# A change to a kernel

A Trainium2 kernel in Tile for eight cores. Each change is traced through the code before it is run; then its result is given, and at the end why.

## The inputs

From the reference program:

~~~python
kernel_name = 'mk_decoder_postln_d1_seqx_r8_0d24fe'
~~~

The reference program's inputs, by name, type and shape, before any split over the cores:

~~~text
x: bfloat16 [16, 100, 128]
ctx_1024: bfloat16 [16, 1444, 128]
L0_attn_Wh: bfloat16 [128, 128]
L0_attn_bh: bfloat16 [128]
L0_attn_Wq: bfloat16 [128, 128]
L0_attn_bq: bfloat16 [128]
L0_attn_Wk: bfloat16 [128, 128]
L0_attn_bk: bfloat16 [128]
L0_attn_Wv: bfloat16 [128, 128]
L0_attn_bv: bfloat16 [128]
L0_attn_beta: bfloat16 [128]
L0_attn_ln_w: bfloat16 [128]
L0_attn_ln_b: bfloat16 [128]
L0_attn_Wo: bfloat16 [128, 128]
L0_attn_bo: bfloat16 [128]
L0_xattn_qln_g: bfloat16 [128]
L0_xattn_qln_b: bfloat16 [128]
L0_xattn_kvln_g: bfloat16 [128]
L0_xattn_kvln_b: bfloat16 [128]
L0_xattn_Wq: bfloat16 [128, 128]
L0_xattn_Wk: bfloat16 [128, 128]
L0_xattn_Wv: bfloat16 [128, 128]
L0_xattn_Wg: bfloat16 [128, 128]
L0_xattn_bg: bfloat16 [128]
L0_xattn_Wo: bfloat16 [128, 128]
L0_ffn_Wr: bfloat16 [128, 8]
L0_ffn_Wg: bfloat16 [8, 128, 512]
L0_ffn_Wu: bfloat16 [8, 128, 512]
L0_ffn_Wd: bfloat16 [8, 512, 128]
~~~

## The kernel

This version passes the check below.

~~~python
import math
import numpy as np
import ml_dtypes
import concourse.tile as tile
from concourse import bass, mybir
N_CORES = 8
NB = 2
NQ = 100
C = 128
NH = 16
KEYS = 1444
NT = 11
REM = KEYS - NT * 128
NE = 8
HID = 512
EPS = 1e-5
HALF = 8 * NQ
DEPTH_SCALE = 1.0 / math.sqrt(12)
F32 = mybir.dt.float32
BF16 = mybir.dt.bfloat16
ALU = mybir.AluOpType
ACT = mybir.ActivationFunctionType
C_ID = 0
C_M144 = 128
C_HM = C_M144 + 144
C_END = C_HM + 4
def _consts():
    a = np.zeros((128, C_END), np.float32)
    a[:, C_ID:C_ID + 128] = np.eye(128)
    j = np.arange(128)
    a[:, C_M144:C_M144 + 128] = (j[:, None] % NH) == (j[None, :] % NH)
    a[:, C_M144 + 128:C_M144 + 144] = (j[:, None] % NH) == np.arange(NH)[None, :]
    for i in range(4):
        a[:, C_HM + i] = ((j % 32) // 8) == i
    return a.astype(ml_dtypes.bfloat16)
def input_shard_spec():
    ax = ("core_a", "core_b", "hbm")
    return {"x": (ax, None, None), "ctx_1024": (ax, None, None)}
def kernel(tc, ins, outs):
    nc = tc.nc
    x, ctx, out = ins["x"], ins["ctx_1024"], outs[0]
    V, S, G, T = nc.vector, nc.scalar, nc.gpsimd, nc.tensor
    consts_d = nc.inline_tensor(_consts())
    from contextlib import ExitStack
    with ExitStack() as es:
        cp = es.enter_context(tc.sbuf_pool(name="cp", bufs=1))
        wk = es.enter_context(tc.sbuf_pool(name="wk", bufs=2))
        pp = es.enter_context(tc.sbuf_pool(name="pp", bufs=4))
        ps = es.enter_context(tc.psum_pool(name="ps", bufs=2))
        def row(name):
            return ins[name][:].unsqueeze(0)
        def col(name):
            return ins[name][:].unsqueeze(1)
        xs = cp.tile([NQ, NB, C], BF16, name="xs")
        nc.sync.dma_start(out=xs[:], in_=x[:, :, :].rearrange("b n c -> n b c"))
        cst = cp.tile([128, C_END], BF16, name="cst")
        S.dma_start(out=cst[:], in_=consts_d[:])
        ident = cst[:, C_ID:C_ID + 128]
        m144 = cst[:, C_M144:C_M144 + 144]
        hmask = cst[:, C_HM:C_HM + 4]
        brow = cp.tile([1, 7, 128], BF16, name="brow")
        BK, BQ, BV, BH, BETA, BO, BG = range(7)
        for i, nm in ((BK, "attn_bk"), (BV, "attn_bv"), (BQ, "attn_bq"), (BH, "attn_bh"), (BETA, "attn_beta")):
            G.dma_start(out=brow[:, i, :], in_=row("L0_" + nm))
        wkvh = cp.tile([128, 3, 128], BF16, name="wkvh")
        wq = cp.tile([128, 128], BF16, name="wq")
        xw = cp.tile([128, 5, 128], BF16, name="xw")
        XQ, XK, XV, XG, XO = range(5)
        cx = cp.tile([128, 23, C], BF16, name="cx")
        wo = cp.tile([128, 128], BF16, name="wo")
        lnw_b = cp.tile([NQ, 128], BF16, name="lnw_b")
        lnb_b = cp.tile([NQ, 128], BF16, name="lnb_b")
        lncol = cp.tile([128, 4], BF16, name="lncol")
        def load_ctx(b, t0, n, eng):
            s0 = 12 * b + t0
            eng.dma_start(out=cx[:, s0:s0 + n, :],
                          in_=ctx[b, 128 * t0:128 * (t0 + n), :].rearrange("(p t) d -> p t d", t=n))
        V.memset(cx[:, 11, :], 0.0)
        nc.sync.dma_start(out=wkvh[:, 0, :], in_=ins["L0_attn_Wk"][:, :])
        nc.sync.dma_start(out=wkvh[:, 1, :], in_=ins["L0_attn_Wv"][:, :])
        nc.sync.dma_start(out=wq[:], in_=ins["L0_attn_Wq"][:, :])
        load_ctx(0, 0, 4, nc.sync)
        nc.sync.dma_start(out=wkvh[:, 2, :], in_=ins["L0_attn_Wh"][:, :])
        nc.sync.dma_start(out=lnw_b[:], in_=ins["L0_attn_ln_w"][:].partition_broadcast(NQ))
        nc.sync.dma_start(out=lnb_b[:], in_=ins["L0_attn_ln_b"][:].partition_broadcast(NQ))
        nc.sync.dma_start(out=xw[:, XK, :], in_=ins["L0_xattn_Wk"][:, :])
        nc.sync.dma_start(out=wo[:], in_=ins["L0_attn_Wo"][:, :])
        nc.sync.dma_start(out=xw[:, XQ, :], in_=ins["L0_xattn_Wq"][:, :])
        nc.sync.dma_start(out=xw[:, XV, :], in_=ins["L0_xattn_Wv"][:, :])
        G.dma_start(out=brow[:, BO, :], in_=row("L0_attn_bo"))
        for i, nm in enumerate(["kvln_g", "kvln_b", "qln_g", "qln_b"]):
            G.dma_start(out=lncol[:, i:i + 1], in_=col("L0_xattn_" + nm))
        G.dma_start(out=brow[:, BG, :], in_=row("L0_xattn_bg"))
        load_ctx(0, 4, 7, nc.sync)
        nc.sync.dma_start(out=xw[:, XG, :], in_=ins["L0_xattn_Wg"][:, :])
        nc.sync.dma_start(out=xw[:, XO, :], in_=ins["L0_xattn_Wo"][:, :])
        nc.sync.dma_start(out=cx[0:REM, 11, :], in_=ctx[0, 128 * NT:KEYS, :])
        nc.sync.dma_start(out=cx[64:64 + REM, 11, :], in_=ctx[1, 128 * NT:KEYS, :])
        load_ctx(1, 0, 11, nc.sync)
        wr = cp.tile([128, NE], BF16, name="wr")
        nc.sync.dma_start(out=wr[:], in_=ins["L0_ffn_Wr"][:, :])
        wg = cp.tile([128, NE, HID], BF16, name="wg")
        wu = cp.tile([128, NE, HID], BF16, name="wu")
        wd = cp.tile([128, NE, HID], BF16, name="wd")
        for h in range(2):
            e = slice(4 * h, 4 * h + 4)
            nc.sync.dma_start(out=wg[:, e, :], in_=ins["L0_ffn_Wg"][e].rearrange("e c h -> c e h"))
            nc.sync.dma_start(out=wu[:, e, :], in_=ins["L0_ffn_Wu"][e].rearrange("e c h -> c e h"))
            nc.sync.dma_start(out=wd[:, e, :].rearrange("p e (t c) -> p e t c", t=4),
                              in_=ins["L0_ffn_Wd"][e].rearrange("e (p t) c -> p e t c", t=4))
        ones = cp.tile([1, 2 * NQ], BF16, name="ones")
        V.memset(ones[:], 1.0)
        vo = cp.tile([NQ, NB, 144], BF16, name="vo")
        V.memset(vo[:, :, 128:144], 1.0)
        tw = cp.tile([1, 4], F32, name="tw")
        S.activation(tw[:, 0:1], ones[:, 0:1], ACT.Sigmoid)
        vext = cp.tile([128, 24, NH, 9], BF16, name="vext")
        V.memset(vext[:, 0:11, :, 8], 1.0)
        V.memset(vext[:, 12:23, :, 8], 1.0)
        for s_, k0 in ((11, 0), (23, 64)):
            G.memset(vext[:, s_, :, :], 0.0)
            G.memset(vext[k0:k0 + REM, s_, :, 8], 1.0)
        xhT = cp.tile([128, 23, 128], BF16, name="xhT")
        neghalf = cp.tile([128, 4], F32, name="neghalf")
        V.memset(neghalf[:], -0.5)
        epsc = cp.tile([128, 2], F32, name="epsc")
        V.memset(epsc[:, 0:1], EPS)
        V.memset(epsc[:, 1:2], EPS * EPS / (1.0 + EPS))
        Pb = [cp.tile([128, HALF + 28], BF16, name="P%d" % i) for i in range(4)]
        for i in range(4):
            G.memset(Pb[i][:, HALF:HALF + 28], 0.0)
        def psm(nm="mm", shape=(128, 512), dt=F32):
            return ps.tile(list(shape), dt, name=nm, tag="mm", bufs=2)
        def psp(nm="pp", shape=(128, 512), dt=F32):
            return ps.tile(list(shape), dt, name=nm, tag="pp", bufs=1)
        def pss():
            return ps.tile([128, 2, 512], F32, name="ss", tag="ss")
        def bn(src, nm):
            st = wk.tile([NQ, 6], F32, name="st" + nm)
            mv = wk.tile([NQ, 2], F32, name="mv" + nm)
            V.bn_stats(st[:], src)
            V.bn_aggr(mv[:], st[:])
            return mv
        def rsqrt(dst, var, eps):
            p, n = var.shape[0], var.shape[1]
            ve = wk.tile([128, 4], F32, name="ve")
            G.tensor_scalar_add(ve[0:p, 0:n], var, eps)
            G.tensor_tensor(out=dst, in0=ve[0:p, 0:n], in1=neghalf[0:p, 0:n], op=ALU.pow)
        xT = cp.tile([128, NB, NQ], BF16, name="xT")
        ks = cp.tile([NQ, NB, 128], BF16, name="ks")
        qT = cp.tile([128, NB, NQ], BF16, name="qT")
        hw = cp.tile([NQ, NB, 128], F32, name="hw")
        hb = cp.tile([NQ, NB, 128], F32, name="hb")
        hmf = cp.tile([128, 4], F32, name="hmf")
        wkm = cp.tile([128, 4, 128], BF16, name="wkm")
        A = cp.tile([128, 4, 512], BF16, name="A")
        wT = cp.tile([128, 3, 128], BF16, name="wT")
        lnf = cp.tile([128, 4], F32, name="lnf")
        Us = [[cp.tile([128, 400], BF16, name="U%d%d" % (b, g)) for g in range(4)] for b in range(NB)]
        x1s = [cp.tile([NQ, 128], F32, name="x1_%d" % b) for b in range(NB)]
        gates = [cp.tile([NQ, 128], F32, name="gate%d" % b) for b in range(NB)]
        x2s = [cp.tile([NQ, 128], F32, name="x2_%d" % b) for b in range(NB)]
        x2bs = [cp.tile([NQ, 128], BF16, name="x2b_%d" % b) for b in range(NB)]
        x2Ts = [cp.tile([128, NQ], BF16, name="x2T_%d" % b) for b in range(NB)]
        xcs = [cp.tile([128, NE, NQ], BF16, name="xc_%d" % b) for b in range(NB)]
        D = {}
        def phase_a(b):
            xb = xs[:, b, :]
            p2 = psm()
            T.matmul(p2[:, 0:144], lhsT=ks[:, b, :], rhs=vo[:, b, :], start=True, stop=True)
            M = wk.tile([128, 144], BF16, name="M")
            V.tensor_mul(M[:], p2[:, 0:144], m144)
            yield "kv"
            p3 = psm()
            T.matmul(p3[0:NQ, 0:144], lhsT=qT[:, b, :], rhs=M[:], start=True, stop=True)
            yield "num"
            r = wk.tile([NQ, 16], F32, name="rden")
            V.reciprocal(r[:], p3[0:NQ, 128:144])
            at = wk.tile([NQ, 128], F32, name="at")
            V.tensor_mul(at[:].rearrange("p (m h) -> p m h", h=NH),
                         p3[0:NQ, 0:128].rearrange("p (m h) -> p m h", h=NH),
                         r[:].unsqueeze(1).to_broadcast([NQ, 8, NH]))
            mv = bn(at[:], "a")
            rs = wk.tile([NQ, 1], F32, name="rsa")
            rsqrt(rs[:], mv[:, 1:2], EPS)
            yield "stat"
            if b:
                yield
            V.scalar_tensor_tensor(at[:], in0=at[:], scalar=mv[:, 0:1], in1=hw[:, b, :],
                                   op0=ALU.subtract, op1=ALU.mult)
            yield "stt"
            gt = wk.tile([NQ, 128], BF16, name="gt")
            V.scalar_tensor_tensor(gt[:], in0=at[:], scalar=rs[:], in1=hb[:, b, :], op0=ALU.mult, op1=ALU.add)
            yield "gt"
            p4 = psm()
            T.matmul(p4[0:NQ, 0:128], lhsT=ones[:, 0:NQ], rhs=brow[:, BO, :], start=True, stop=False)
            pg = psm("gTp", (128, NQ), BF16)
            T.transpose(pg[:], gt[:], ident[0:NQ, 0:NQ])
            yield "T"
            gT = wk.tile([128, NQ], BF16, name="gT")
            V.tensor_copy(gT[:], pg[:])
            yield "gT"
            T.matmul(p4[0:NQ, 0:128], lhsT=gT[:], rhs=wo[:], start=False, stop=True)
            yield "wo"
            y = wk.tile([NQ, 128], F32, name="ya")
            V.scalar_tensor_tensor(y[:], in0=p4[0:NQ, 0:128], scalar=0.0, in1=xb, op0=ALU.max, op1=ALU.add)
            yield from phase_a2(b, y)
        def phase_a2(b, y):
            mv = bn(y[:], "b")
            r2 = wk.tile([NQ, 2], F32, name="r2")
            rsqrt(r2[:, 0:1], mv[:, 1:2], EPS * EPS / (1.0 + EPS))
            rsqrt(r2[:, 1:2], mv[:, 1:2], EPS)
            yield "stat2"
            if b:
                yield
            z = wk.tile([NQ, 128], BF16, name="z")
            V.tensor_scalar(z[:], y[:], mv[:, 0:1], r2[:, 0:1], op0=ALU.subtract, op1=ALU.mult)
            yield "z"
            pz = psm("zTp", (128, NQ), BF16)
            T.transpose(pz[:], z[:], ident[0:NQ, 0:NQ])
            yield "zT"
            qn = wk.tile([128, NQ], BF16, name="qn")
            V.tensor_scalar(qn[:], pz[:], lnf[:, 2:3], lnf[:, 3:4], op0=ALU.mult, op1=ALU.add)
            D["a", b] = (y, mv, r2, qn)
            yield "qn"
        def make_u(b):
            qn = D["a", b][3]
            ups = []
            for g in range(4):
                up = psm()[:] if g < 2 or b else pss()[:, 0, :] if g == 2 else psp()[:]
                for i in range(4):
                    T.matmul(up[:, NQ * i:NQ * i + NQ], lhsT=A[:, g, 128 * i:128 * i + 128], rhs=qn[:],
                             start=True, stop=True)
                if b == 0 and g % 2 == 0:
                    S.copy(out=Us[b][g][:], in_=up[:, 0:400])
                else:
                    V.tensor_copy(Us[b][g][:], up[:, 0:400])
                yield
        def phase_b(b):
            y, mv, r2, qn = D["a", b]
            V.tensor_scalar(x1s[b][:], y[:], mv[:, 0:1], r2[:, 1:2], op0=ALU.subtract, op1=ALU.mult)
            p6 = psm()
            T.matmul(p6[0:NQ, 0:128], lhsT=ones[:, 0:NQ], rhs=brow[:, BG, :], start=True, stop=False)
            T.matmul(p6[0:NQ, 0:128], lhsT=qn[:], rhs=wT[:, 1, :], start=False, stop=True)
            yield
            yield
            S.activation(gates[b][:], p6[0:NQ, 0:128], ACT.Tanh, scale=0.5)
            G.tensor_scalar(gates[b][:], gates[b][:], 1.0, 0.5, op0=ALU.add, op1=ALU.mult)
            yield
        groups = {0: (0, 2), 6: (2, 2), 1: (4, 4), 2: (8, 4), 3: (12, 4), 4: (16, 4), 5: (20, 3)}
        def pbn(gi, t):
            t0, n = groups[gi]
            if t == 0:
                D["p", gi] = (wk.tile([128, 4, 6], F32, name="cst6"), wk.tile([128, 4, 2], F32, name="cmv", bufs=3),
                              wk.tile([128, 4], F32, name="crs", bufs=3))
            if t < n:
                V.bn_stats(D["p", gi][0][:, t, :], cx[:, t0 + t, :])
        def paggr(gi):
            t0, n = groups[gi]
            st, mv, rs = D["p", gi]
            for t in range(n):
                V.bn_aggr(mv[:, t, :], st[:, t, :])
            rsqrt(rs[:, 0:n], mv[:, 0:n, 1], EPS)
        def pnorm(gi, ts, eng):
            t0, n = groups[gi]
            st, mv, rs = D["p", gi]
            if ("xh", gi) not in D:
                D["xh", gi] = wk.tile([128, 4, 128], BF16, name="xh")
            xh = D["xh", gi]
            for t in ts:
                if t < n:
                    eng.tensor_scalar(xh[:, t, :], cx[:, t0 + t, :], mv[:, t, 0:1], rs[:, t:t + 1],
                                      op0=ALU.subtract, op1=ALU.mult)
        def ptrans(gi):
            t0, n = groups[gi]
            pt = psp("xhTp", (128, 4, 128), BF16)
            for t in range(n):
                T.transpose(pt[:, t, :], D["xh", gi][:, t, :], ident)
                if t == n - 1:
                    V.tensor_scalar(xhT[:, t0:t0 + n, :], pt[:, 0:n, :], lnf[:, 0:1], lnf[:, 1:2],
                                    op0=ALU.mult, op1=ALU.add)
                    if gi == 2:
                        V.memset(xhT[:, 11, REM:64], 0.0)
                        V.memset(xhT[:, 11, 64 + REM:128], 0.0)
                yield
        def vproj(gi):
            t0, n = groups[gi]
            pv = psp()
            for t in range(n):
                T.matmul(pv[:, 128 * t:128 * t + 128], lhsT=xhT[:, t0 + t, :], rhs=wT[:, 0, :], start=True, stop=True)
                if t < n - 1:
                    yield
            m = 3 if gi == 2 else n
            V.tensor_copy(vext[:, t0:t0 + m, :, 0:8],
                          pv[:, 0:128 * m].rearrange("p (t h e) -> p t h e", h=NH, e=8))
            if gi == 2:
                for s_, k0 in ((11, 0), (23, 64)):
                    V.tensor_copy(vext[k0:k0 + REM, s_, :, 0:8],
                                  pv[k0:k0 + REM, 384:512].rearrange("p (h e) -> p h e", e=8))
            yield
        SC = 1.0 / math.sqrt(8.0)
        def score(k, slot, half, parts):
            P = Pb[k % 4]
            sp = pss()
            for g2 in range(2):
                for (b, k0, kn) in parts:
                    T.matmul(sp[k0:k0 + kn, g2, 0:400], lhsT=xhT[:, slot, k0:k0 + kn],
                             rhs=Us[b][2 * half + g2][:], start=True, stop=True, tile_position=(0, k0))
            S.activation(P[:, 0:HALF].rearrange("p (g c) -> p g c", g=2), sp[:, :, 0:400], ACT.Exp, scale=SC)
        def apply(k, slot, half, parts):
            P = Pb[k % 4]
            for (b, k0, kn) in parts:
                vs = 23 if k0 else slot
                for h in range(8):
                    hh = 8 * half + h
                    T.matmul(acc[:, b, 9 * hh:9 * hh + 9], lhsT=P[:, NQ * h:NQ * h + 128],
                             rhs=vext[:, vs, hh, :], start=(k == 0 and h == 0),
                             stop=(slot == (11 if b == 0 else 22)), skip_group_check=True)
        def layernorm(y, dsts):
            mv = bn(y, "c")
            rs = wk.tile([NQ, 1], F32, name="rsc")
            rsqrt(rs[:], mv[:, 1:2], EPS)
            yield 2
            for d in dsts:
                V.tensor_scalar(d, y, mv[:, 0:1], rs[:], op0=ALU.subtract, op1=ALU.mult)
        def post_attn(b):
            ac = wk.tile([NQ, 144], F32, name="ac")
            V.tensor_copy(ac[:], acc[0:NQ, b, :])
            t9 = ac[:].rearrange("q (h e) -> q h e", e=9)
            r = wk.tile([NQ, NH], F32, name="rx")
            V.reciprocal(r[:], t9[:, :, 8])
            yg = wk.tile([NQ, NH, 8], F32, name="yg")
            V.tensor_mul(yg[:], t9[:, :, 0:8], r[:].unsqueeze(2).to_broadcast([NQ, NH, 8]))
            yb = wk.tile([NQ, 128], BF16, name="yb")
            V.tensor_mul(yb[:], yg[:].rearrange("q h e -> q (h e)"), gates[b][:])
            yield 1
            py = psm("yTp", (128, NQ), BF16)
            T.transpose(py[:], yb[:], ident[0:NQ, 0:NQ])
            yield 0
            yT = wk.tile([128, NQ], BF16, name="yT")
            V.tensor_copy(yT[:], py[:])
            yield 1
            po = psm()
            T.matmul(po[0:NQ, 0:128], lhsT=yT[:], rhs=wT[:, 2, :], start=True, stop=True)
            yield 0
            y = wk.tile([NQ, 128], F32, name="yx")
            V.tensor_add(y[:], po[0:NQ, 0:128], x1s[b][:])
            yield from layernorm(y[:], [x2bs[b][:], x2s[b][:]])
            yield 1
        def route(b):
            px = psm("x2Tp", (128, NQ), BF16)
            T.transpose(px[:], x2bs[b][:], ident[0:NQ, 0:NQ])
            yield 0
            V.tensor_copy(x2Ts[b][:], px[:])
            yield 1
            pr = psm()
            T.matmul(pr[0:NQ, 0:NE], lhsT=x2Ts[b][:], rhs=wr[:], start=True, stop=True)
            yield 0
            mx = wk.tile([NQ, 8], F32, name="mx")
            V.max(mx[:], pr[0:NQ, 0:NE])
            nm = wk.tile([NQ, 1], F32, name="nmx")
            V.tensor_scalar(nm[:], mx[:, 0:1], mx[:, 1:2], -0.5, op0=ALU.add, op1=ALU.mult)
            mk = wk.tile([NQ, NE], F32, name="mk")
            V.tensor_scalar(mk[:], pr[0:NQ, 0:NE], mx[:, 1:2], 0.5 * DEPTH_SCALE, op0=ALU.is_ge, op1=ALU.mult)
            yield 1
            th = wk.tile([NQ, NE], F32, name="th")
            S.activation(th[:], pr[0:NQ, 0:NE], ACT.Tanh, bias=nm[:])
            yield 1
            cw = wk.tile([NQ, NE], BF16, name="cw")
            V.scalar_tensor_tensor(cw[:], in0=th[:], scalar=1.0, in1=mk[:], op0=ALU.add, op1=ALU.mult)
            dg = wk.tile([NQ, NE, NQ], BF16, name="dg")
            for k in range(2):
                V.tensor_mul(dg[:, 4 * k:4 * k + 4, :], ident[0:NQ, 0:NQ].unsqueeze(1).to_broadcast([NQ, 4, NQ]),
                             cw[:, 4 * k:4 * k + 4].unsqueeze(2).to_broadcast([NQ, 4, NQ]))
                yield 1
                pc = psm()
                T.matmul(pc[:, 0:400], lhsT=x2bs[b][:], rhs=dg[:, 4 * k:4 * k + 4, :].rearrange("q e n -> q (e n)"),
                         start=True, stop=True)
                yield 0
                dst = xcs[b][:, 4 * k:4 * k + 4, :].rearrange("c e n -> c (e n)")
                if b == 1:
                    S.copy(out=dst, in_=pc[:, 0:400])
                else:
                    V.tensor_copy(dst, pc[:, 0:400])
                yield 1
        def lagged(g):
            for lag in g:
                for _ in range((lag or 0) + 1):
                    yield
        mine = [cp.tile([NQ, C], BF16, name="mine%d" % b) for b in range(NB)]
        class Ffn:
            def __init__(self, b, po):
                self.b, self.po, self.ps, self.h = b, po, {}, {}
            def g(self, e, slot=None):
                if slot is None:
                    t = pss()
                    slot = (t[:, 0, :], t[:, 1, :])
                self.ps[e] = slot
                for t in range(4):
                    T.matmul(slot[0][:, NQ * t:NQ * t + NQ], lhsT=wg[:, e, t::4], rhs=x2Ts[self.b][:],
                             start=True, stop=True)
            def u(self, e):
                for t in range(4):
                    T.matmul(self.ps[e][1][:, NQ * t:NQ * t + NQ], lhsT=wu[:, e, t::4], rhs=xcs[self.b][:, e, :],
                             start=True, stop=True)
            def gu(self, e, slot=None):
                self.g(e, slot)
                self.u(e)
            def silu(self, e):
                self.s = wk.tile([128, 400], BF16, name="sg", bufs=4)
                S.activation(self.s[:], self.ps[e][0][:, 0:400], ACT.Silu)
                self.h[e] = self.s
            def mul(self, e):
                hh = wk.tile([128, 400], BF16, name="hh", bufs=4)
                V.tensor_mul(hh[:], self.h[e][:], self.ps[e][1][:, 0:400])
                self.h[e] = hh
            def mul_pool(self, e):
                ub = wk.tile([128, 400], BF16, name="ub", bufs=3)
                S.copy(out=ub[:], in_=self.ps[e][1][:, 0:400])
                hh = wk.tile([128, 400], BF16, name="hh", bufs=4)
                G.tensor_mul(hh[:], self.h[e][:], ub[:])
                self.h[e] = hh
            def down(self, e):
                for t in range(4):
                    T.matmul(self.po[0:NQ, 0:128], lhsT=self.h[e][:, NQ * t:NQ * t + NQ],
                             rhs=wd[:, e, 128 * t:128 * t + 128],
                             start=(e == 0 and t == 0), stop=(e == NE - 1 and t == 3))
            def finish(self):
                y = wk.tile([NQ, 128], F32, name="yf")
                V.tensor_add(y[:], self.po[0:NQ, 0:128], x2s[self.b][:])
                yield from layernorm(y[:], [mine[self.b][:]])
        def weights_a():
            for i in range(4):
                S.mul(wkm[:, i, :], xw[:, XK, :], hmf[:, i:i + 1])
        def weights_b():
            for gp in range(2):
                pa = pss()
                for g2 in range(2):
                    g = 2 * gp + g2
                    T.matmul(pa[:, g2, :], lhsT=xw[32 * g:32 * g + 32, XQ, :],
                             rhs=wkm[32 * g:32 * g + 32, :, :].rearrange("p i d -> p (i d)"),
                             start=True, stop=True, tile_position=(32 * g, 0))
                S.copy(out=A[:, 2 * gp:2 * gp + 2, :], in_=pa[:])
        def weights_c(ks_):
            pt = psm("wTp", (128, 3, 128), BF16)
            for k in ks_:
                T.transpose(pt[:, k, :], xw[:, (XV, XG, XO)[k], :], ident)
            V.tensor_copy(out=wT[:, ks_[0]:ks_[-1] + 1, :],
                          in_=pt[:, ks_[0]:ks_[-1] + 1, :])
        def pull(g, n=1):
            for _ in range(n):
                if next(g, "end") == "end":
                    return
        def chain(*gs):
            for g in gs:
                yield from g
        man = es.enter_context(tc.manual_schedule())
        jk = ps.tile([128, 512], F32, name="junk", tag="acc", bufs=1)
        def warm(n):
            for _ in range(n):
                T.matmul(jk[:, 0:128], lhsT=cst[:, 0:128], rhs=cst[:, 0:128], start=True, stop=True)
        ptx = psm("xTp", (128, NB, NQ), BF16)
        for b in range(NB):
            T.transpose(ptx[:, b, :], xs[:, b, :], ident[0:NQ, 0:NQ])
        V.tensor_copy(xT[:], ptx[:])
        V.tensor_copy(hmf[:], hmask)
        pkv = [pss() for b in range(NB)]
        def proj(o, b, wi, rows):
            for j, rr in enumerate(rows):
                T.matmul(o, lhsT=ones[:, 0:NQ], rhs=brow[:, rr, :], start=(j == 0), stop=False)
            T.matmul(o, lhsT=xT[:, b, :], rhs=wkvh[:, wi, :], start=False, stop=True)
            return o
        ko = proj(pkv[0][0:NQ, 0, 0:128], 0, 0, [BK])
        S.activation(ks[:, 0, :], ko, ACT.Sigmoid)
        vp = psm("vp")
        proj(vp[0:NQ, 0:128], 0, 1, [BV])
        V.tensor_copy(vo[:, 0, 0:128], vp[0:NQ, 0:128])
        pq = psp("pq")
        T.matmul(pq[:, 0:200], lhsT=brow[:, BQ, :], rhs=ones[:], start=True, stop=False)
        T.matmul(pq[:, 0:200], lhsT=wq[:], rhs=xT[:].rearrange("c b q -> c (b q)"), start=False, stop=True)
        S.activation(qT[:].rearrange("c b q -> c (b q)"), pq[:, 0:200], ACT.Sigmoid)
        pbn(0, 0)
        p2 = psm()
        T.matmul(p2[:, 0:144], lhsT=ks[:, 0, :], rhs=vo[:, 0, :], start=True, stop=True)
        M = wk.tile([128, 144], BF16, name="M")
        V.tensor_mul(M[:], p2[:, 0:144], m144)
        h0 = proj(pkv[1][0:NQ, 0, 0:128], 0, 2, [BH, BETA])
        hb0 = wk.tile([NQ, 128], BF16, name="hb0", bufs=1)
        V.tensor_mul(hb0[:], h0, lnb_b[:])
        p3 = psm()
        T.matmul(p3[0:NQ, 0:144], lhsT=qT[:, 0, :], rhs=M[:], start=True, stop=True)
        r = wk.tile([NQ, 16], F32, name="rden")
        V.reciprocal(r[:], p3[0:NQ, 128:144])
        aa = wk.tile([NQ, 128], F32, name="at")
        V.tensor_mul(aa[:].rearrange("p (m h) -> p m h", h=NH),
                     p3[0:NQ, 0:128].rearrange("p (m h) -> p m h", h=NH),
                     r[:].unsqueeze(1).to_broadcast([NQ, 8, NH]))
        V.tensor_mul(hw[:, 0, :], h0, lnw_b[:])
        mva = bn(aa[:], "a")
        k1 = proj(pkv[0][0:NQ, 0, 0:128], 1, 0, [BK])
        ph = psm("hbTp", (128, NQ), BF16)
        T.transpose(ph[:], hb0[:], ident[0:NQ, 0:NQ])
        hbT = wk.tile([128, NQ], BF16, name="hbT", bufs=1)
        S.copy(out=hbT[:], in_=ph[:])
        S.activation(ks[:, 1, :], k1, ACT.Sigmoid)
        rs = wk.tile([NQ, 1], F32, name="rsa")
        rsqrt(rs[:], mva[:, 1:2], EPS)
        at_ = wk.tile([NQ, 128], BF16, name="atb", bufs=1)
        V.scalar_tensor_tensor(at_[:], in0=aa[:], scalar=mva[:, 0:1], in1=hw[:, 0, :],
                               op0=ALU.subtract, op1=ALU.mult)
        pP2 = psp("pP2")
        T.matmul(pP2[0:NQ, 0:128], lhsT=ones[:, 0:NQ], rhs=brow[:, BO, :], start=True, stop=False)
        T.matmul(pP2[0:NQ, 0:128], lhsT=hbT[:], rhs=wo[:], start=False, stop=True)
        P2 = wk.tile([NQ, 128], F32, name="P2", bufs=1)
        S.copy(out=P2[:], in_=pP2[0:NQ, 0:128])
        weights_a()
        pg = psm("gTp", (128, NQ), BF16)
        T.transpose(pg[:], at_[:], ident[0:NQ, 0:NQ])
        gT = wk.tile([128, NQ], BF16, name="gT")
        V.tensor_copy(gT[:], pg[:])
        p4 = psm()
        T.matmul(p4[0:NQ, 0:128], lhsT=gT[:], rhs=wo[:], start=True, stop=True)
        pbn(0, 1)
        paggr(0)
        ya = wk.tile([NQ, 128], F32, name="ya")
        V.scalar_tensor_tensor(ya[:], in0=p4[0:NQ, 0:128], scalar=rs[:], in1=P2[:], op0=ALU.mult, op1=ALU.add)
        V.scalar_tensor_tensor(ya[:], in0=ya[:], scalar=0.0, in1=xs[:, 0, :], op0=ALU.max, op1=ALU.add)
        a0 = phase_a2(0, ya)
        S.activation(tw[:, 1:2], epsc[0:1, 0:1], ACT.Exp)
        weights_b()
        pull(a0)
        V.tensor_copy(lnf[:], lncol[:])
        V.tensor_scalar_mul(lnf[:, 2:3], lnf[:, 2:3], (1.0 + EPS) ** -0.5)
        pnorm(0, [0, 1], V)
        weights_c([0])
        warm(8)
        pull(a0)
        for _ in ptrans(0):
            pass
        pull(a0)
        warm(3)
        pull(a0)
        for _ in vproj(0):
            pass
        pbn(6, 0)
        pbn(6, 1)
        paggr(6)
        for _ in make_u(0):
            pass
        a1 = phase_a(1)
        steps = []
        for t in range(NT):
            for half in range(2):
                steps.append((t, half, [(0, 0, 128)]))
        for half in range(2):
            steps.append((11, half, [(0, 0, 64), (1, 64, 64)]))
        for t in range(NT):
            for half in range(2):
                steps.append((12 + t, half, [(1, 0, 128)]))
        fill = {}
        def at(k, g, n=100):
            for i in range(k, k + n):
                fill.setdefault(i, []).append(g)
        def call(f, *args):
            f(*args)
            yield
        def twice(g):
            while next(g, "end") != "end":
                next(g, "end")
                yield
        def vh1():
            vh = psm("vh")
            for (c0, wi, rows) in ((0, 1, [BV]), (128, 2, [BH, BETA])):
                proj(vh[0:NQ, c0:c0 + 128], 1, wi, rows)
            V.tensor_copy(vo[:, 1, 0:128], vh[0:NQ, 0:128])
            V.tensor_mul(hw[:, 1, :], vh[0:NQ, 128:256], lnw_b[:])
            V.tensor_mul(hb[:, 1, :], vh[0:NQ, 128:256], lnb_b[:])
        a1 = phase_a(1)
        at(0, call(pnorm, 6, [0, 1], V), 1)
        at(1, twice(ptrans(6)), 1)
        for t in range(4):
            at(t // 2, call(pbn, 1, t), 1)
        at(1, call(paggr, 1), 1)
        at(2, twice(vproj(6)), 1)
        at(2, call(vh1), 1)
        at(3, call(pnorm, 1, [0], G), 1)
        at(3, a1, 1)
        at(4, call(pnorm, 1, [1, 2, 3], V), 1)
        p1 = ptrans(1)
        for t in range(4):
            at(5 + t // 3, p1, 1)
        at(4, chain(a1, make_u(1)))
        at(7, twice(vproj(1)), 3)
        at(12, call(weights_c, [1, 2]))
        at(24, phase_b(0))
        at(30, phase_b(1))
        for g in range(2, 6):
            j = 8 * g
            e = 2 if g == 2 else 0
            for t in range(4):
                at(j - 13 + e + t // 2, call(pbn, g, t), 1)
            at(j - 12 + e, call(paggr, g), 1)
            for t in range(4):
                at(j - 11 + e + t, call(pnorm, g, [t], G if t < 3 else V), 1)
            at(j - 7 + e, ptrans(g), 4)
            at(j - 3 + e, vproj(g) if g > 2 else twice(vproj(g)), 4)
        at(26, lagged(chain(post_attn(0), route(0))))
        for k, st in enumerate(steps):
            score(k, *st)
            if k == 1:
                acc = ps.tile([128, 2, 144], F32, name="acc", tag="acc", bufs=1)
            if k >= 2:
                apply(k - 2, *steps[k - 2])
            for g in fill.get(k, []):
                pull(g)
        for k in (44, 45):
            apply(k, *steps[k])
        for k in range(46, 90):
            for g in fill.get(k, []):
                pull(g)
        every = [cp.tile([NQ, N_CORES, C], BF16, name="every%d" % b) for b in range(NB)]
        with tc.collective(replica_groups=[list(range(8))], shared_outs=[e[:] for e in every], sems=2) as cc:
            def send(b):
                cc.remote_dma_broadcast_einops(every[b][:], mine[b][:], remote_sem=cc.sems[b],
                                               repeat="R p f -> S p R f")
            def store(b):
                cc.wait_inc(cc.sems[b], 16, acquire=[every[b][:]])
                o = out[b::2, :, :].rearrange("r n c -> n r c")
                nc.sync.dma_start(out=o[0:96], in_=every[b][0:96])
                S.dma_start(out=o[96:NQ], in_=every[b][96:NQ])
            S.activation(tw[:, 3:4], epsc[0:1, 0:1], ACT.Silu)
            f0 = Ffn(0, psp("facc0"))
            c1 = chain(post_attn(1), route(1))
            def c(n=1):
                pull(c1, n)
            f0.gu(0)
            f0.gu(1)
            c()
            f0.silu(0)
            c(2)
            f0.silu(1)
            c(2)
            f0.mul(0)
            f0.mul(1)
            f0.gu(2)
            f0.down(0)
            f0.gu(3)
            f0.down(1)
            c()
            f0.silu(2)
            f0.mul_pool(2)
            c(2)
            c()
            f0.silu(3)
            c()
            f0.gu(4)
            c()
            f0.mul_pool(3)
            f0.down(2)
            f0.gu(5)
            c()
            f0.silu(4)
            c(2)
            f0.mul_pool(4)
            c()
            f0.silu(5)
            f0.down(3)
            f0.gu(6)
            c(3)
            f0.mul_pool(5)
            f0.silu(6)
            f0.mul(6)
            f0.down(4)
            f0.gu(7)
            f0.silu(7)
            f0.mul(7)
            f1 = Ffn(1, ps.tile([128, 512], F32, name="facc1", tag="acc", bufs=1))
            f1.gu(0)
            f0.down(5)
            f0.down(6)
            f1.gu(1)
            f0.down(7)
            fin = f0.finish()
            f1.gu(2, (psm()[:], psm()[:]))
            for e in range(NE):
                f1.silu(e)
                f1.mul(e)
                if e == 1:
                    pull(fin)
                if e == 3:
                    pull(fin)
                    send(0)
                f1.down(e)
                if e + 3 < NE:
                    f1.gu(e + 3, (psm()[:], psm()[:]) if e % 3 == 2 else None)
                if e == 6:
                    store(0)
            for _ in f1.finish():
                pass
            send(1)
            store(1)
~~~

## The check

Each version is built for the chip and then run in the instruction-level simulator with its race detector on. The run must end, and the outputs must be finite and agree with the reference within bounds. A version can fail by a data race, a semaphore race, a deadlock, NaN or inf, wrong values, a read of memory that it has not written, or a refusal by the build. The simulator fills memory that was never written with NaN and refuses most reads of bytes that still belong to an earlier tile. Tile gives a tile its slot at its first write; tiles of one tag take their slots in the order in which the code first writes them, while other ready work may be reordered; a deadlock over slots is found when the kernel is built. The race detector takes semaphore waits and drains, with what follows from them, as order. Queue order serves between TensorE's matmuls and transposes, except in the row-tile case below; on another engine it does not order a compute instruction's write after an earlier compute instruction's read, whatever the distance. It also counts as data races, when nothing orders them, two engines on one PSUM bank and 32-partition quadrant, reads included; two matmuls from different row tiles of one tiling mode into one bank and quadrant; and two Pool instructions in which different Q7 cores both read or both write the same 16 partitions, the cores being counted from each operand's start partition. A wait on an engine's compute instruction covers its earlier compute instructions. Most reads of SBUF or PSUM bytes last written under another tensor's name are refused, padding included.

## Change 1, to the kernel above

~~~diff
--- before.py
+++ after.py
@@ -162,7 +162,8 @@
         x2s = [cp.tile([NQ, 128], F32, name="x2_%d" % b) for b in range(NB)]
         x2bs = [cp.tile([NQ, 128], BF16, name="x2b_%d" % b) for b in range(NB)]
         x2Ts = [cp.tile([128, NQ], BF16, name="x2T_%d" % b) for b in range(NB)]
-        xcs = [cp.tile([128, NE, NQ], BF16, name="xc_%d" % b) for b in range(NB)]
+        xcs = [cp.tile([128, NE, NQ], BF16, name="xc_0")]
+        cws = [cp.tile([NQ, NE], F32, name="cw_%d" % b) for b in range(NB)]
         D = {}
         def phase_a(b):
             xb = xs[:, b, :]
@@ -323,7 +324,9 @@
             yield 2
             for d in dsts:
                 V.tensor_scalar(d, y, mv[:, 0:1], rs[:], op0=ALU.subtract, op1=ALU.mult)
-        def post_attn(b):
+        def psa(nm="ch", shape=(128, 512), dt=F32):
+            return ps.tile(list(shape), dt, name=nm, tag="acc", bufs=1)
+        def post_attn(b, pst):
             ac = wk.tile([NQ, 144], F32, name="ac")
             V.tensor_copy(ac[:], acc[0:NQ, b, :])
             t9 = ac[:].rearrange("q (h e) -> q h e", e=9)
@@ -333,83 +336,87 @@
             V.tensor_mul(yg[:], t9[:, :, 0:8], r[:].unsqueeze(2).to_broadcast([NQ, NH, 8]))
             yb = wk.tile([NQ, 128], BF16, name="yb")
             V.tensor_mul(yb[:], yg[:].rearrange("q h e -> q (h e)"), gates[b][:])
-            yield 1
-            py = psm("yTp", (128, NQ), BF16)
+            yield
+            py = pst("yTp", (128, NQ), BF16)
             T.transpose(py[:], yb[:], ident[0:NQ, 0:NQ])
-            yield 0
             yT = wk.tile([128, NQ], BF16, name="yT")
             V.tensor_copy(yT[:], py[:])
-            yield 1
-            po = psm()
+            yield
+            po = pst("wop")
             T.matmul(po[0:NQ, 0:128], lhsT=yT[:], rhs=wT[:, 2, :], start=True, stop=True)
-            yield 0
             y = wk.tile([NQ, 128], F32, name="yx")
             V.tensor_add(y[:], po[0:NQ, 0:128], x1s[b][:])
-            yield from layernorm(y[:], [x2bs[b][:], x2s[b][:]])
-            yield 1
-        def route(b):
-            px = psm("x2Tp", (128, NQ), BF16)
+            yield
+            mv = bn(y[:], "c")
+            rs = wk.tile([NQ, 1], F32, name="rsc")
+            rsqrt(rs[:], mv[:, 1:2], EPS)
+            yield
+            V.tensor_scalar(x2bs[b][:], y[:], mv[:, 0:1], rs[:], op0=ALU.subtract, op1=ALU.mult)
+            yield
+            px = pst("x2Tp", (128, NQ), BF16)
             T.transpose(px[:], x2bs[b][:], ident[0:NQ, 0:NQ])
-            yield 0
             V.tensor_copy(x2Ts[b][:], px[:])
-            yield 1
-            pr = psm()
+            yield
+            V.tensor_scalar(x2s[b][:], y[:], mv[:, 0:1], rs[:], op0=ALU.subtract, op1=ALU.mult)
+            pr = pst("lgp")
             T.matmul(pr[0:NQ, 0:NE], lhsT=x2Ts[b][:], rhs=wr[:], start=True, stop=True)
-            yield 0
+            yield
+            lg = wk.tile([NQ, NE], F32, name="lg")
+            V.tensor_copy(lg[:], pr[0:NQ, 0:NE])
             mx = wk.tile([NQ, 8], F32, name="mx")
-            V.max(mx[:], pr[0:NQ, 0:NE])
+            V.max(mx[:], lg[:])
             nm = wk.tile([NQ, 1], F32, name="nmx")
             V.tensor_scalar(nm[:], mx[:, 0:1], mx[:, 1:2], -0.5, op0=ALU.add, op1=ALU.mult)
             mk = wk.tile([NQ, NE], F32, name="mk")
-            V.tensor_scalar(mk[:], pr[0:NQ, 0:NE], mx[:, 1:2], 0.5 * DEPTH_SCALE, op0=ALU.is_ge, op1=ALU.mult)
-            yield 1
+            V.tensor_scalar(mk[:], lg[:], mx[:, 1:2], 0.5 * DEPTH_SCALE, op0=ALU.is_ge, op1=ALU.mult)
+            yield
             th = wk.tile([NQ, NE], F32, name="th")
-            S.activation(th[:], pr[0:NQ, 0:NE], ACT.Tanh, bias=nm[:])
-            yield 1
-            cw = wk.tile([NQ, NE], BF16, name="cw")
-            V.scalar_tensor_tensor(cw[:], in0=th[:], scalar=1.0, in1=mk[:], op0=ALU.add, op1=ALU.mult)
+            S.activation(th[:], lg[:], ACT.Tanh, bias=nm[:])
+            V.scalar_tensor_tensor(cws[b][:], in0=th[:], scalar=1.0, in1=mk[:], op0=ALU.add, op1=ALU.mult)
+            yield
+        def scale_x(b):
             dg = wk.tile([NQ, NE, NQ], BF16, name="dg")
             for k in range(2):
                 V.tensor_mul(dg[:, 4 * k:4 * k + 4, :], ident[0:NQ, 0:NQ].unsqueeze(1).to_broadcast([NQ, 4, NQ]),
-                             cw[:, 4 * k:4 * k + 4].unsqueeze(2).to_broadcast([NQ, 4, NQ]))
-                yield 1
+                             cws[b][:, 4 * k:4 * k + 4].unsqueeze(2).to_broadcast([NQ, 4, NQ]))
+                yield
                 pc = psm()
                 T.matmul(pc[:, 0:400], lhsT=x2bs[b][:], rhs=dg[:, 4 * k:4 * k + 4, :].rearrange("q e n -> q (e n)"),
                          start=True, stop=True)
-                yield 0
-                dst = xcs[b][:, 4 * k:4 * k + 4, :].rearrange("c e n -> c (e n)")
-                if b == 1:
-                    S.copy(out=dst, in_=pc[:, 0:400])
-                else:
-                    V.tensor_copy(dst, pc[:, 0:400])
-                yield 1
+                V.tensor_copy(xcs[b][:, 4 * k:4 * k + 4, :].rearrange("c e n -> c (e n)"), pc[:, 0:400])
+                yield
         def lagged(g):
-            for lag in g:
-                for _ in range((lag or 0) + 1):
+            for n, _ in enumerate(g):
+                yield
+                if n == 3:
                     yield
         mine = [cp.tile([NQ, C], BF16, name="mine%d" % b) for b in range(NB)]
         class Ffn:
-            def __init__(self, b, po):
-                self.b, self.po, self.ps, self.h = b, po, {}, {}
-            def g(self, e, slot=None):
-                if slot is None:
-                    t = pss()
-                    slot = (t[:, 0, :], t[:, 1, :])
+            def __init__(self, b, late):
+                self.b, self.late, self.ps, self.h = b, late, {}, {}
+                if late:
+                    self.y = x2s[b]
+                else:
+                    self.po = psp("facc")
+            def g(self, e, slot):
                 self.ps[e] = slot
                 for t in range(4):
                     T.matmul(slot[0][:, NQ * t:NQ * t + NQ], lhsT=wg[:, e, t::4], rhs=x2Ts[self.b][:],
                              start=True, stop=True)
             def u(self, e):
                 for t in range(4):
-                    T.matmul(self.ps[e][1][:, NQ * t:NQ * t + NQ], lhsT=wu[:, e, t::4], rhs=xcs[self.b][:, e, :],
-                             start=True, stop=True)
+                    T.matmul(self.ps[e][1][:, NQ * t:NQ * t + NQ], lhsT=wu[:, e, t::4],
+                             rhs=x2Ts[self.b][:] if self.late else xcs[self.b][:, e, :], start=True, stop=True)
             def gu(self, e, slot=None):
+                if slot is None:
+                    t = pss()
+                    slot = (t[:, 0, :], t[:, 1, :])
                 self.g(e, slot)
                 self.u(e)
             def silu(self, e):
-                self.s = wk.tile([128, 400], BF16, name="sg", bufs=4)
-                S.activation(self.s[:], self.ps[e][0][:, 0:400], ACT.Silu)
-                self.h[e] = self.s
+                s = wk.tile([128, 400], BF16, name="sg", bufs=4)
+                S.activation(s[:], self.ps[e][0][:, 0:400], ACT.Silu)
+                self.h[e] = s
             def mul(self, e):
                 hh = wk.tile([128, 400], BF16, name="hh", bufs=4)
                 V.tensor_mul(hh[:], self.h[e][:], self.ps[e][1][:, 0:400])
@@ -421,14 +428,32 @@
                 G.tensor_mul(hh[:], self.h[e][:], ub[:])
                 self.h[e] = hh
             def down(self, e):
+                po = (psa("dn") if e % 2 == 0 else psp("dn")) if self.late else self.po
                 for t in range(4):
-                    T.matmul(self.po[0:NQ, 0:128], lhsT=self.h[e][:, NQ * t:NQ * t + NQ],
+                    T.matmul(po[0:NQ, 0:128], lhsT=self.h[e][:, NQ * t:NQ * t + NQ],
                              rhs=wd[:, e, 128 * t:128 * t + 128],
-                             start=(e == 0 and t == 0), stop=(e == NE - 1 and t == 3))
-            def finish(self):
+                             start=(t == 0 and (self.late or e == 0)), stop=(t == 3 and (self.late or e == NE - 1)))
+                self.h[e] = po
+            def add(self, e):
+                y = wk.tile([NQ, 128], F32, name="yl", bufs=2)
+                V.scalar_tensor_tensor(y[:], in0=self.h[e][0:NQ, 0:128], scalar=cws[self.b][:, e:e + 1],
+                                       in1=self.y[:], op0=ALU.mult, op1=ALU.add)
+                self.y = y
+            def residual(self):
                 y = wk.tile([NQ, 128], F32, name="yf")
                 V.tensor_add(y[:], self.po[0:NQ, 0:128], x2s[self.b][:])
-                yield from layernorm(y[:], [mine[self.b][:]])
+                self.y = y
+            def stats(self):
+                self.mv = bn(self.y[:], "c")
+                self.rs = wk.tile([NQ, 1], F32, name="rsc")
+                rsqrt(self.rs[:], self.mv[:, 1:2], EPS)
+            def norm(self):
+                V.tensor_scalar(mine[self.b][:], self.y[:], self.mv[:, 0:1], self.rs[:], op0=ALU.subtract, op1=ALU.mult)
+            def final(self):
+                mv = bn(self.y[:], "c")
+                sd = wk.tile([NQ, 1], F32, name="sd")
+                S.activation(sd[:], mv[:, 1:2], ACT.Sqrt, bias=epsc[0:NQ, 0:1])
+                V.tensor_scalar(mine[self.b][:], self.y[:], mv[:, 0:1], sd[:], op0=ALU.subtract, op1=ALU.divide)
         def weights_a():
             for i in range(4):
                 S.mul(wkm[:, i, :], xw[:, XK, :], hmf[:, i:i + 1])
@@ -604,7 +629,7 @@
                 at(j - 11 + e + t, call(pnorm, g, [t], G if t < 3 else V), 1)
             at(j - 7 + e, ptrans(g), 4)
             at(j - 3 + e, vproj(g) if g > 2 else twice(vproj(g)), 4)
-        at(26, lagged(chain(post_attn(0), route(0))))
+        at(25, lagged(chain(post_attn(0, psm), scale_x(0))))
         for k, st in enumerate(steps):
             score(k, *st)
             if k == 1:
@@ -629,73 +654,75 @@
                 nc.sync.dma_start(out=o[0:96], in_=every[b][0:96])
                 S.dma_start(out=o[96:NQ], in_=every[b][96:NQ])
             S.activation(tw[:, 3:4], epsc[0:1, 0:1], ACT.Silu)
-            f0 = Ffn(0, psp("facc0"))
-            c1 = chain(post_attn(1), route(1))
+            f0, f1 = Ffn(0, False), Ffn(1, True)
+            c1 = post_attn(1, psa)
             def c(n=1):
                 pull(c1, n)
-            f0.gu(0)
+            def mm2():
+                return (psm()[:], psm()[:])
+            f0.gu(0, mm2())
+            c()
             f0.gu(1)
-            c()
             f0.silu(0)
-            c(2)
+            c()
+            f0.gu(2)
             f0.silu(1)
-            c(2)
             f0.mul(0)
+            c()
+            f0.silu(2)
+            f0.gu(3, mm2())
+            f0.down(0)
+            c()
             f0.mul(1)
-            f0.gu(2)
-            f0.down(0)
-            f0.gu(3)
+            f0.gu(4)
             f0.down(1)
-            c()
-            f0.silu(2)
-            f0.mul_pool(2)
-            c(2)
-            c()
             f0.silu(3)
-            c()
-            f0.gu(4)
-            c()
             f0.mul_pool(3)
+            f0.mul(2)
+            f0.gu(5)
             f0.down(2)
-            f0.gu(5)
-            c()
             f0.silu(4)
-            c(2)
-            f0.mul_pool(4)
+            c()
+            f0.mul(4)
             c()
             f0.silu(5)
+            f0.gu(6, mm2())
             f0.down(3)
-            f0.gu(6)
-            c(3)
-            f0.mul_pool(5)
+            f0.down(4)
+            c()
+            f0.gu(7)
+            f0.mul(5)
             f0.silu(6)
+            f0.down(5)
+            c()
             f0.mul(6)
-            f0.down(4)
-            f0.gu(7)
             f0.silu(7)
-            f0.mul(7)
-            f1 = Ffn(1, ps.tile([128, 512], F32, name="facc1", tag="acc", bufs=1))
+            c()
             f1.gu(0)
-            f0.down(5)
+            f0.mul_pool(7)
             f0.down(6)
-            f1.gu(1)
+            f1.gu(1, mm2())
+            f1.silu(0)
+            f1.mul(0)
             f0.down(7)
-            fin = f0.finish()
-            f1.gu(2, (psm()[:], psm()[:]))
+            f0.residual()
+            f0.stats()
+            f1.gu(2)
             for e in range(NE):
-                f1.silu(e)
-                f1.mul(e)
+                if e + 1 < NE:
+                    f1.silu(e + 1)
                 if e == 1:
-                    pull(fin)
-                if e == 3:
-                    pull(fin)
+                    f0.norm()
                     send(0)
                 f1.down(e)
+                if e + 1 < NE:
+                    f1.mul(e + 1)
+                f1.add(e)
                 if e + 3 < NE:
-                    f1.gu(e + 3, (psm()[:], psm()[:]) if e % 3 == 2 else None)
+                    f1.gu(e + 3, mm2() if e % 3 == 1 else None)
                 if e == 6:
                     store(0)
-            for _ in f1.finish():
-                pass
+                    S.activation(tw[:, 2:3], epsc[0:1, 0:1], ACT.Sqrt)
+            f1.final()
             send(1)
             store(1)
~~~

### Trace

1. The diff, hunk by hunk.
- `xcs` shrinks to one tile, `xc_0`; `cws` adds two `[NQ, NE]` F32 tiles (32 B a partition each).
- `psa` is added: a PSUM tile on tag `acc`, bufs=1.
- `post_attn(b, pst)` absorbs the old `route`: tags `mm` or `acc`, new SBUF tile `lg`, the x2b and x2 writes split, bare yields, `cws[b]` in place of `cw`.
- `scale_x(b)` keeps the `dg` and `xcs` part. `lagged` now pauses once more only after segment n=3.
- `Ffn` takes `late`. For b=1, `u` reads `x2Ts`, `down` writes fresh `dn` tiles on `acc` or `pp`, and `add` scales by `cws` into tag `yl`. `residual`, `stats`, `norm` and `final` replace `finish`.
- `at(26, ...)` becomes `at(25, lagged(chain(post_attn(0, psm), scale_x(0))))`.
- The tail reorders the `gu`, `silu`, `mul`, `down` and `c()` calls, adds `mm2`, and adds a Sqrt activation on `tw[:, 2:3]`.

2. `xcs` and `cws`. Does anything still index `xcs[1]`? `scale_x` is called only with 0, and `u` reads `x2Ts[self.b][:] if self.late else xcs[self.b][:, e, :]`, with f1 late. Closed. `cws[1]` is written in the ninth segment of `post_attn(1)`. The calls of `c()` before `f1.gu(0)` are: after gu(0), silu(0), mul(0), down(0), silu(4), mul(4), down(4), down(5) and silu(7), which is nine. So `cws[1]` exists before `f1.add(0)`, and `x2Ts[1]` (sixth segment) before `f1.gu(0)`. Space falls by a 1600-byte tile against growth of `cws` and the small `yl` tiles.

3. Arithmetic of the late path. Up is linear in its input, so a per-token weight applied after down, `in0=self.h[e][0:NQ, 0:128], scalar=cws[self.b][:, e:e + 1]`, gives the same sum as scaling x before up. The chain starts at `self.y = x2s[b]`, which is the residual. `DEPTH_SCALE` is in `mk`, hence in `cws`. Values agree.

4. PSUM slots of tag `ss` (two slots). gu(1) and gu(2) fill them. gu(4) follows mul(1), gu(5) follows mul(2), gu(7) follows mul(4), f1.gu(0) follows mul(5), and f1.gu(2) follows mul_pool(7). In the loop, gu(3) at e=0 follows f1.mul(0), gu(5) at e=2 follows mul(2), and gu(6) at e=3 follows mul(3). Each last reader is written ahead of its successor. For `mm`: f0.gu(0), gu(3) after mul(0), gu(6) after the copy in mul_pool(3), f1.gu(1) after mul(6), gu(4) at e=1 after f1.mul(1), gu(7) at e=4 after mul(4). No cycle.

5. Tags `acc` and `pp`. `yTp`, `wop`, `x2Tp`, `lgp` and then `dn` for even e pass through one slot. `acc` itself is last read by the `ac` copy in the first `c()`, and `yTp` is first written in the second. `lgp` is read by `V.tensor_copy(lg[:], pr[0:NQ, 0:NE])` in segment 8, before down(0) of f1. `facc` is read by `residual()` before f1.down(1). down(2) follows add(0). Closed.

6. SBUF rings `sg` and `hh`, four slots each. The fifth `sg`, silu(4), follows mul(0); silu(7) follows mul_pool(3). `hh` order is 0, 1, 3, 2, 4, 5, 6, 7: mul(4) follows down(0), mul(6) follows down(3), mul_pool(7) follows down(2), f1.mul(0) follows down(4). Closed.

7. Legality. `final` gives ScalarE a `[P, 1]` bias, `epsc[0:NQ, 0:1]`, set to EPS by memset; `add` has one PSUM tensor input and one SBUF. The Trainium skill's PSUM page allows a VectorE instruction at most one tensor input from PSUM, which `add` and `residual` keep. GpSimd reads `ub` in SBUF, not PSUM. Closed.

8. The new start at k=25. First question: is `acc[:, 0, :]` complete? Steps 0 to 21 are slots 0 to 10, 22 and 23 are slot 11, and the loop runs `apply(k - 2, ...)` before the fill. At k=25 it emits apply(23), the last with b=0, before the pull. Complete.

9. Second question: are the other inputs of the first segment of `post_attn(0)` written by then? That segment runs up to its first yield and contains `V.tensor_mul(yb[:], yg[:].rearrange("q h e -> q (h e)"), gates[b][:])`. The only writers of `gates[0]` are in `phase_b(0)`, registered by `at(24, phase_b(0))`, one pull per k:
- k=24: `x1s[0]`, the two `p6` matmuls, first `yield`.
- k=25: straight to the second `yield`; nothing is issued.
- k=26: `S.activation(gates[b][:], p6[0:NQ, 0:128], ACT.Tanh, scale=0.5)` and the GpSimd `tensor_scalar`.

10. Does `lagged` delay the first segment? `for n, _ in enumerate(g): yield` runs `g` to its first yield before it yields itself, so its first pull, at k=25, issues the `yb` multiply. The extra pause is only after n=3. Fill order within k=25 places `phase_b(0)` first, but that pull reaches only its second yield. With the former start at 26, the same list order put the gate's writes just ahead of the multiply; that margin was zero, and the move by one takes it below zero.

11. Could a scheduler or tracker put the read after the write? Dependencies follow the code's order of accesses: a read recorded before the first write has no producer, and the later activation becomes a write after a read. `gates[0]` is a `cp` tile with its own name and no earlier writer anywhere, no memset among them. So the multiply reads 128 F32 columns on 100 partitions that nothing has written.

12. The remaining reads at this start: `x1s[0]` is written at k=24 and read in the third segment at k=27; `wT[:, 2, :]` is written by `weights_c([1, 2])` at k=12. `x2s[0]`, `cws[0]` and `xcs[0]` are written inside the same chain, which ends before k=90. These close.

13. Weighing. Slots, banks, arithmetic and the call count of the tail all close. One fault is certain on every schedule: at k=25 the code reads `gates[0]` before its first write at k=26. Had it slipped through, the bytes would be NaN fill and would reach core outputs through `yb`, but the read itself comes first. The forecast is a failure by a read of never-written memory, with NaN as the less likely label.

Verdict before the run: it reads memory that it has not written, or goes out of bounds (chance of passing: 4 in 100).

### Result

The version read memory that it had not written, or went out of bounds.

~~~text
concourse.bass_interp.WorkerFailure: Worker process crashed during simulation: 1 (exit code 1), 2 (exit code 1), 3 (exit code 1), 4 (exit code 1), 5 (exit code 1), 6 (exit code 1), 7 (exit code 1), 8 (exit code 1)
Worker 1 raised RuntimeError: Attempt to read data for sbuf tensor gate0_207 (id: 52) accessed memory that's uninitialized
(The other workers' errors are in this exception's `raised`, and on stderr.)
~~~

## Trying a fix

Steps 9 to 11 found this fault: the message's `gate0_207` is `gates[0]`, read by the `yb` multiply at k=25 ahead of its first write at k=26. Starting `phase_b(0)` at 23 supplies that write and keeps the new start at 25.

~~~diff
--- before.py
+++ after.py
@@ -618,5 +618,5 @@
         at(7, twice(vproj(1)), 3)
         at(12, call(weights_c, [1, 2]))
-        at(24, phase_b(0))
+        at(23, phase_b(0))
         at(30, phase_b(1))
         for g in range(2, 6):
~~~

`phase_b(0)` now issues the Tanh and the Pool scaling at k=25, and its earlier place in the fill list puts them before the multiply. Its inputs exist by k=23: `wT` since k=12, `qn` before the loop. `make_u(1)` ends at k=20, so tag `mm` is free for `p6`. In code order `phase_b(1)` still reads its `p6` before `lgp` is first written at k=32. The reordered tail, unrun so far, is the remaining risk. Chance of passing: 88 in 100.

The patched version stopped with an error in the simulator.

~~~text
concourse.bass_interp.WorkerFailure: Worker process crashed during simulation: 1 (exit code 1), 2 (exit code 1), 3 (exit code 1), 5 (exit code 1), 6 (exit code 1), 7 (exit code 1), 8 (exit code 1)
Worker 1 raised NotImplementedError: DVE TensorScalarPtr wait:S[Activation_88]>=86 out=[dt.bfloat16@mine1_219_set:[[128, 100], [1, 128]]] in=[dt.float32@yl_1643_set:[[128, 100], [1, 128]], dt.float32@mvc_1646_set:[[2, 100], [1, 1]], dt.float32@sd_1649_set:[[1, 100], [1, 1]]] op0=AluOpType.subtract reverse0=False op1=AluOpType.divide reverse1=False apply_transpose=False is_tensor_scalar_addr=False is_scalar_tensor_tensor=False is_tensor_tensor_scan=False negate_second_output=False  update:S[DVE_88]++1 layer=timed_kernel: divide has no VectorE implementation on trn2 (neuron-cc rejects it); use G [cut]
(The other workers' errors are in this exception's `raised`, and on stderr.)
~~~

### A second try, on top of the first

The first fault is gone: no read of `gates[0]` is reported, and worker 1 got as far as `mine1_219_set`. A second fault that it hid now shows. The message, cut after "use G", names the VectorE instruction with output `mine1`, inputs `yl`, `mvc` and `sd`, and `op1` divide, which has no VectorE implementation on trn2. That is the `V.tensor_scalar` at the end of `final`, added by change 1; step 7 checked only that method's bias operand. The repair has to divide by the standard deviation with supported operations. `V.reciprocal` already serves `rden` and `rx`, so one reciprocal of the `[NQ, 1]` tile `sd`, followed by subtract and mult, keeps the Sqrt on ScalarE and leaves the multiply on the engine the change chose. No other printed line uses divide.

~~~diff
--- before.py
+++ after.py
@@ -454,5 +454,7 @@
                 sd = wk.tile([NQ, 1], F32, name="sd")
                 S.activation(sd[:], mv[:, 1:2], ACT.Sqrt, bias=epsc[0:NQ, 0:1])
-                V.tensor_scalar(mine[self.b][:], self.y[:], mv[:, 0:1], sd[:], op0=ALU.subtract, op1=ALU.divide)
+                rsd = wk.tile([NQ, 1], F32, name="rsd")
+                V.reciprocal(rsd[:], sd[:])
+                V.tensor_scalar(mine[self.b][:], self.y[:], mv[:, 0:1], rsd[:], op0=ALU.subtract, op1=ALU.mult)
         def weights_a():
             for i in range(4):
~~~

Subtract and mult with two `[NQ, 1]` F32 scalars is the form `norm` already uses, and the reciprocal comes between `sd` and its only reader. The new tag `rsd` holds one F32 per partition in each of two slots, far less than the dropped `xcs` tile. Rounding changes far below BF16. Only `send(1)`, `store(1)` and the final comparison and race reports remain unseen, so a third hidden fault is possible but unlikely. Chance of passing: 90 in 100.

The patched version passed the check.

The patched version passes, so both faults are cured, and the first try's run had shown that the one-number move of `phase_b(0)` by itself ends the unwritten read; no run was made on a chip. The start at 25 and the Sqrt on ScalarE are kept. One small VectorE instruction is added, and no order beyond need. The gate's writes again stand just ahead of the multiply, at k=25, by list order alone.

## Why change 1 failed

Two rules decide the case. The check refuses most reads of unwritten memory, this VectorE read of `gates[0]` among them, and Tile takes producers from the code's order of accesses. With the former start at 26, fill-list order alone put the gate's write first. A chip would be harmed by that fault: `yb` would be scaled by whatever bytes the slot held (not run).

A third rule, for the fault that the first one hid, comes from the simulator's message: VectorE has no divide on trn2, and neuron-cc rejects it. Before the change, `finish` multiplied by a `pow` result from GpSimd.

The trace in hindsight. The forecast was right about the failure of change 1. Step 9 decided it: it laid the pulls of `phase_b(0)` at k=24, 25 and 26 against the multiply, and step 10 showed that `lagged` does not delay the first segment. The result settles the doubt of step 11, whether a scheduler could put the write first: it did not.

Step 7 closed legality without asking whether VectorE implements the divide in `final`, so "One fault is certain" in step 13 left a second one uncounted; the first try's run showed it. Change 1 reached the simulator, so its build had found no deadlock over the slots and rings of steps 4 to 6; its run stopped too early to test the tail itself. Recounted, the counts of steps 2 and 4 to 6 hold, nine `c()` calls included, and the patched version, which keeps the tail's order, passed.

To carry over. When a hand-placed fill generator is moved to an earlier step, list each tile its first segment reads, and find the step at which the segment that writes that tile is pulled; a producer placed in the same step by list order leaves no room for a move. For each operation new to an engine, ask also whether that engine implements it.
